# A change to a kernel

A Trainium2 kernel in raw Bass. Each change is traced through the code before it is run; then its result is given, and at the end why.

## The inputs

From the reference program:

~~~python
kernel_name = 'mk_gnn_preln_d4_gnn_r32_810ac8'
~~~

The reference program's inputs, by name, type and shape:

~~~text
x: float32 [3125, 64]
src: int32 [103125]
dst: int32 [103125]
edge_attr_64: float32 [103125, 64]
edge_attr_8: float32 [103125, 8]
edge_weight: float32 [103125]
L0_gnn_W: float32 [64, 64]
L0_gnn_a: float32 [1, 128]
L0_gnn_ln_gamma: float32 [64]
L0_gnn_ln_beta: float32 [64]
L1_gnn_Wk1: float32 [64, 64]
L1_gnn_Wk2: float32 [64, 64]
L1_gnn_Wk3: float32 [64, 576]
L1_gnn_Wv1: float32 [64, 64]
L1_gnn_Wv2: float32 [64, 64]
L1_gnn_Wv3: float32 [64, 576]
L1_gnn_W_logit: float32 [128, 4]
L1_gnn_W_out: float32 [576, 64]
L2_gnn_W: float32 [64, 64]
L2_gnn_a_src: float32 [64]
L2_gnn_a_dst: float32 [64]
L2_gnn_b: float32 [64]
L3_gnn_attn_w: float32 [128]
~~~

## The kernel

This version passes the check below. Parts that the changes do not touch are left out, as marked.

~~~python
from contextlib import ExitStack, contextmanager
import concourse.bass as bass
from concourse import mybir
P = 128
N, D, E = 3125, 64, 103125
NB = -(-N // P)
NP = NB * P
W = 808
K = 4
T = W // K
TW = K * P
S = 8
PAD_SRC, PAD_DST = NP, NP - 1
KG = 8
G, GW = W // KG, KG * P
COLS = 512
NJ = -(-N // COLS)
CROW = 3126
CSIZE = P * NB * CROW
DUMP = NP * N + 1
BEFORE = 2048.0
BIG = 1.0e30
EPS = 1e-5
HEADS = ((0, 10), (10, 28), (28, 46), (46, 64))
ORDER = (0, 2, 1, 3)
HROWS = NP + P
C_ID, C_DUMP, C_SEL, C_NID = 0, P, P + KG, P + KG + 4 * P
C_ALL = C_NID + NB
class Steps:
    def __init__(self, eng, sem):
        self.eng, self.sem, self.n, self.var = eng, sem, 0, None
    def ran(self, ins):
        ins.then_inc(self.sem, 1)
        self.n += 1
    def settle(self):
        if self.var is None:
            if self.n:
                self.eng.wait_ge(self.sem, self.n)
        else:
            self.eng.wait_ge(self.sem, self.var + self.n)
    def do(self, ins):
        self.ran(ins)
        self.settle()
    @contextmanager
    def loop(self, trips, steps):
        n = self.n
        with self.eng.Fori(0, trips) as i:
            self.var = i * steps
            yield i
            assert self.n - n == steps, (self.n - n, steps)
        self.var, self.n = None, n + trips * steps
def build(nc, x_in, src_in, dst_in, dst_before, dst_after, ea64, ea8, ew, w0, a0, gam, bet, wk1, wk2, wk3, wv1, wv2, wv3,
          wlog, wout, w2, a2s, a2d, b2, aw3, const, pair_weights, out):
    F32, BF16, I32 = mybir.dt.float32, mybir.dt.bfloat16, mybir.dt.int32
    ALU, ACT, AX = mybir.AluOpType, mybir.ActivationFunctionType, mybir.AxisListType.X
    c_flat = nc.dram_tensor("c_flat", (CSIZE, 1), F32).ap()
    c_zero_v = c_flat.rearrange("(p b f) o -> p b (f o)", p=P, b=NB)
    c_rows = c_flat[0:NP * N, :].rearrange("(b p f) o -> b p (f o)", b=NB, p=P)
    pair_rows = nc.dram_tensor("pair_rows", (G, GW), F32).ap()
    h_table = nc.dram_tensor("h_table", (HROWS, D), F32).ap()
    xs_dump = nc.dram_tensor("xs_dump", (P, W * D), F32).ap()
    hs_dump = nc.dram_tensor("hs_dump", (T, 3 * D, TW), BF16).ap()
    run_rows = nc.dram_tensor("run_rows", (P * W, D), F32).ap()
    run_v = run_rows.rearrange("(p c) f -> p (c f)", p=P)
    carry_rows = nc.dram_tensor("carry_rows", (P, D), F32).ap()
    ea64_v = ea64.rearrange("p c f -> p (c f)")
    with ExitStack() as ctx:
        def sb(name, shape, dt=F32):
            return ctx.enter_context(nc.sbuf_tensor(name, shape, dt))
        def sem(name):
            return ctx.enter_context(nc.semaphore(name))
# ... lines 72 to 99 left out
        ARENA = 29700
# ... lines 101 to 104 left out
            def __init__(self):
                self.at = 0
            def __call__(self, cols, dt=F32):
                words = cols if dt in (F32, I32) else -(-cols // 2)
                assert self.at + words <= ARENA, (self.at, words)
                v = arena[:, self.at:self.at + words]
                self.at += words
                return v if dt == F32 else v.bitcast(dt)
# ... lines 113 to 118 left out
        cb.at = NP
# ... lines 120 to 149 left out
        logit = c1(W * 4).rearrange("p (c h) -> p c h", h=4)
# ... lines 151 to 156 left out
        wl = c1(4)
        stage_at = c1.at
        def stage():
            c = Carve()
            c.at = stage_at
            return c
# ... lines 163 to 169 left out
        sht = [cw(TW, BF16) for _ in range(2)]
        ut = [cw(TW) for _ in range(2)]
        h1 = cw(TW)
        h2k = [cw(TW) for _ in range(2)]
        h2v = [cw(TW) for _ in range(2)]
        hs = [cw(3 * TW, BF16).rearrange("p (k n) -> p k n", k=3) for _ in range(2)]
        bt = [cw(TW) for _ in range(4)]
        prod = [cw(TW) for _ in range(2)]
# ... lines 178 to 209 left out
        ps = [ctx.enter_context(nc.psum_tensor(f"ps{i}", [P, COLS], F32)) for i in range(8)]
# ... lines 211 to 236 left out
        h2v_out = [sem(f"h2v_out{i}") for i in range(2)]
        tr_ps, eat_sb, u_ready, ut_ps, ut_sb = (
            sem("tr_ps"), sem("eat_sb"), sem("u_ready"), sem("ut_ps"), sem("ut_sb"))
        sh_ready, hs_ready = sem("sh_ready"), sem("hs_ready")
        h1_ps, h1_sb, h2k_ps, h2v_ps, h2k_sb, h2v_sb = (
            sem("h1_ps"), sem("h1_sb"), sem("h2k_ps"), sem("h2v_ps"), sem("h2k_sb"), sem("h2v_sb"))
        tb_ps, bt_sb, yk_ps, prod_sb, lg_ps, lg_sb = (
            sem("tb_ps"), sem("bt_sb"), sem("yk_ps"), sem("prod_sb"), sem("lg_ps"), sem("lg_sb"))
# ... lines 245 to 258 left out
        def barrier(eng, k):
            eng.drain().then_inc(phase, 1)
            eng.wait_ge(phase, 5 * k)
        def at(sem_, value, eng):
            if not (isinstance(value, int) and value <= 0):
                eng.wait_ge(sem_, value)
        def fence(eng, go):
            eng.sem_inc(go, 1)
        SLOT = {0: 0, 2: 1, 3: 2}
        PASS = {0: (0,), 2: (1, 2), 3: (3, 4)}
        block = ctx.enter_context(nc.Block())
        def over_blocks(eng, body):
            body(0, 0, 0)
            with eng.Fori(0, (NB - 1) // 2) as i:
                body(i * 2 + 1, 1, i)
                body(i * 2 + 2, 0, i + 1)
        @block.sync
        def _(sp):
# ... lines 277 to 303 left out
            def load_group(g, par, turn):
                if turn is not None:
                    sp.wait_ge(group_ready, turn)
                sp.dma_start(fb[par], pair_rows[bass.ds(g, 1), :].to_broadcast([P, GW])).then_inc(fb_in[par], 16)
            load_group(0, 0, None)
            load_group(1, 1, None)
# ... lines 310 to 314 left out
            def load_pass(used, base):
                def one(b, par):
                    sp.dma_start(ctile[par], c_rows[bass.ds(b, 1), :, :].rearrange("o p f -> (o p) f")).then_inc(c_in[par], 16)
                one(0, 0)
                one(1, 1)
                with sp.Fori(0, (NB - 3) // 2) as i:
                    for r in range(2):
                        sp.wait_ge(used, i * 2 + (base + 1 + r))
                        one(i * 2 + (2 + r), r)
                sp.wait_ge(used, base + NB - 2)
                one(NB - 1, (NB - 1) % 2)
# ... lines 326 to 340 left out
            sp.dma_start(w2v[D:P, :], wv2).then_inc(wloaded, 16)
            sp.dma_start(wl, wlog).then_inc(wloaded, 16)
            sp.dma_start(wo[4][0:D, :], wout[0:D, :]).then_inc(wloaded, 16)
            wout_v = wout[D:D * 9, :].rearrange("(d s) o -> s d o", s=S)
# ... lines 345 to 347 left out
            def p1_load(t, par):
                sp.dma_start(ea[par], ea64_v[:, bass.ds(t * (K * D), K * D)]).then_inc(ea_in[par], 16)
            def p1_stores(t, par, xs_n, h2_n):
                if xs_n is not None:
                    sp.wait_ge(gathered[par], xs_n)
                    sp.dma_start(xs_dump[:, bass.ds(t * (K * D), K * D)], xs[par]).then_inc(xs_out[par], 16)
                if h2_n is not None:
                    sp.wait_ge(hs_ready, t)
                    sp.dma_start(hs_dump[bass.ds(t - 1, 1), :, :].rearrange("o (k d) n -> (o d) k n", k=3), hs[1 - par][0:D, :, :]).then_inc(h2v_out[1 - par], 16)
            full = 2 * K * 16
            p1_load(0, 0)
            p1_load(1, 1)
            p1_stores(0, 0, full, None)
            sp.wait_ge(tr_ps, 1)
            p1_load(2, 0)
            p1_stores(1, 1, full, 1)
            with sp.Fori(0, (T - 4) // 2) as i:
                for r in range(2):
                    sp.wait_ge(tr_ps, i * 2 + (2 + r))
                    p1_load(i * 2 + (3 + r), 1 - r)
                    p1_stores(i * 2 + (2 + r), r, i * full + 2 * full, 1)
            sp.wait_ge(tr_ps, T - 2)
            p1_load(T - 1, 1)
            p1_stores(T - 2, 0, (T // 2) * full, 1)
            p1_stores(T - 1, 1, (T // 2) * full, 1)
            p1_stores(T, 0, None, 1)
            for par in range(2):
                sp.wait_ge(xs_out[par], 16 * (T // 2))
                sp.wait_ge(h2v_out[par], 16 * (T // 2))
            barrier(sp, 4)
            sp.dma_start(wedge, ew).then_inc(split_in, 16)
# ... lines 379 to 381 left out
            def p2_rows(t, par):
                sp.dma_start(xs2[par], xs_dump[:, bass.ds(t * (K * D), K * D)]).then_inc(tile_in[par], 16)
            def p2_hidden(t, par):
                for k in range(2):
                    sp.dma_start(hv[par][k], hs_dump[bass.ds(t, 1), k * D:k * D + P, :].rearrange("o p f -> (o p) f")).then_inc(hidden_in[par], 16)
            def p2_store(t, par):
                sp.wait_ge(run_sb, t + 1)
                sp.dma_start(run_v[:, bass.ds(t * (K * D), K * D)], run[par]).then_inc(run_out[par], 16)
            def p2_turn(t, par, store=True, rows=True):
                sp.wait_ge(y_ps, t * 5 - 5)
                p2_hidden(t, par)
                if store:
                    p2_store(t - 3, 1 - par)
                if rows:
                    sp.wait_ge(xa_sb, t)
                    p2_rows(t + 1, 1 - par)
# ... lines 398 to 427 left out
        def _(pool):
            pool.wait_ge(rows_ready, 1)
            for b in range(NB):
                if b >= 2:
                    pool.wait_ge(row_counted, b - 1)
                pool.indirect_dma_start(out=found[b % 2], out_offset=None, in_=dst_in,
                                        in_offset=bass.IndirectOffsetOnAxis(ap=row_i[:, b:b + 1], axis=0)).then_inc(row_found[b % 2], 16)
            pool.wait_ge(c_zeroed, 16 * NB)
            def scatter(g, par):
                pool.wait_ge(group_ready, g + 1)
                if not isinstance(g, int):
                    fence(pool, pool_go)
                for k in range(KG):
                    pool.indirect_dma_start(out=c_flat, out_offset=bass.IndirectOffsetOnAxis(ap=cidx[par][:, k:k + 1], axis=0),
                                            in_=count[par][:, k:k + 1], in_offset=None,
                                            compute_op=ALU.add, oob_is_err=True).then_inc(scattered, 16)
                pool.wait_ge(scattered, (g + 1) * (16 * KG))
# ... lines 445 to 455 left out
            def p1_gather(t, par, n):
# ... lines 457 to 465 left out
                for k in range(2 * K):
                    to = (xs, xd)[k // K][par]
                    pool.indirect_dma_start(out=to[:, (k % K) * D:(k % K + 1) * D], out_offset=None, in_=h_table,
                                            in_offset=bass.IndirectOffsetOnAxis(ap=gidx[par][:, k:k + 1], axis=0)).then_inc(gathered[par], 16)
            p1_gather(0, 0, None)
            p1_gather(1, 1, None)
# ... lines 472 to 499 left out
            for b in range(NB):
                pool.indirect_dma_start(out=got_a[:, b, :], out_offset=None, in_=run_rows,
                                        in_offset=bass.IndirectOffsetOnAxis(ap=end_i[:, b:b + 1], axis=0)).then_inc(sums_in, 16)
            pool.wait_ge(carry_out, 16)
            for b in range(NB):
                pool.indirect_dma_start(out=got_b[:, b, :], out_offset=None, in_=carry_rows,
                                        in_offset=bass.IndirectOffsetOnAxis(ap=row_i[:, b:b + 1], axis=0)).then_inc(sums_in, 16)
            barrier(pool, 8)
            for k in range(2):
                def shift(b, par, i):
                    pool.wait_ge(arg_ready, b + (1 + NB * (1 + k)))
                    pool.tensor_tensor(mask[par], mask[par], m_row[:, 0:N], ALU.subtract).then_inc(shifted, 1)
                pool.wait_ge(mrow_ready, k + 1)
                over_blocks(pool, shift)
                barrier(pool, 9 + k)
        @block.tensor
        def _(pe):
# ... lines 517 to 520 left out
            for k in range(2):
                last = pe.transpose(ps[1 + k][0:D, 0:D], wtmp[:, k, :], ident[0:D, 0:D])
            last.then_inc(setup_a, 1)
            pe.wait_ge(setup_d, 5)
            pe.matmul(ps[3][0:D, 0:2], wtmp[:, 0, :], vtmp[:, 0, :], start=True, stop=True)
            pe.matmul(ps[4][0:D, 0:2], wtmp[:, 2, :], vtmp[:, 1, :], start=True, stop=True).then_inc(setup_a, 1)
            pe.wait_ge(setup_d, 6)
            def node_stage(k, layer):
                slot = SLOT[layer]
                pe.wait_ge(h_ready, layer + 1)
                for b in range(NB):
                    last = pe.transpose(ps[b // 4][0:D, (b % 4) * P:(b % 4 + 1) * P], h[:, b, :], ident)
                    if b % 4 == 3 or b == NB - 1:
                        last.then_inc(ht_ps, 1)
                pe.wait_ge(ht_sb, NJ * (k + 1))
                for b in range(NB):
                    last = pe.matmul(ps[b // 7][:, (b % 7) * (D + 2):(b % 7 + 1) * (D + 2)], ht[:, b * P:(b + 1) * P], main[:, slot, :],
                                     start=True, stop=True)
                    if b % 7 == 6 or b == NB - 1:
                        last.then_inc(proj_ps, 1)
                for j in range(NJ):
                    if j == 4:
                        pe.wait_ge(proj_sb, 4 * (k + 1))
                    n = min(COLS, NP - j * COLS)
                    pe.matmul(ps[(4 + j) % 8][:, 0:n], vrep[:, slot, :], ht[:, j * COLS:j * COLS + n], start=True, stop=True).then_inc(brow_ps, 1)
            def sums(base, rows):
                def body(b, par, i):
                    pe.wait_ge(p_ready, b + (base + 1))
                    if not isinstance(b, int):
                        fence(pe, pe_go)
                    for j in range(NJ):
                        n = min(COLS, N - j * COLS)
                        last = pe.matmul(ps[j][0:rows, 0:n], lw[par][:, 0:rows], ptile[par][:, j * COLS:j * COLS + n],
                                         start=isinstance(b, int) and b == 0, stop=isinstance(b, int) and b == NB - 1)
                    last.then_inc(pv_done, 1)
                body(0, 0, 0)
                with pe.Fori(0, (NB - 3) // 2) as i:
# ... lines 558 to 561 left out
            def back(k, rows):
                pe.wait_ge(ot_sb, NJ * (k + 1))
                pe.wait_ge(ot_clear, k + 1)
                for b in range(NB):
                    last = pe.transpose(ps[b // 7][:, (b % 7) * rows:(b % 7 + 1) * rows], ot[0:rows, b * P:(b + 1) * P], ident[0:rows, 0:rows])
                    if b % 7 == 6 or b == NB - 1:
                        last.then_inc(agg_ps, 1)
            node_stage(0, 0)
            barrier(pe, 1)
            sums(0, D)
            back(0, D)
            barrier(pe, 2)
            barrier(pe, 3)
            pe.wait_ge(weights_in, 1)
            def p1(t, par, front, heavy, late, n):
                q = 1 - par
                wait = lambda s_, v: at(s_, v, pe)
                def guard():
                    if not isinstance(t, int):
                        fence(pe, pe_go)
                def tb(j):
                    wait(bt_sb, (t - 1) * 4 + j - 1)
                    if j == 0:
                        wait(ut_sb, t * 2)
                    guard()
                    pe.matmul(ps[5 + j % 2][:, :], sel[:, j, :], sht[q], start=True, stop=True).then_inc(tb_ps, 1)
                def kmm(j):
                    wait(bt_sb, (t - 1) * 4 + j + 1)
                    guard()
                    last = pe.matmul(ps[7][D:P, :], k3[j], bt[j], start=j == 0, stop=j == 3)
                    if j == 3:
                        last.then_inc(yk_ps, 1)
                if late:
                    wait(prod_sb, t - 1)
                    guard()
                    for c in range(K):
                        last = pe.matmul(ps[7][:, ORDER[c] * 4:(ORDER[c] + 1) * 4], prod[par][:, c * P:(c + 1) * P], wl, start=True, stop=True)
                    last.then_inc(lg_ps, 1)
                if heavy:
                    tb(0)
                    tb(1)
                if front:
                    pe.wait_ge(ea_in[par], n * 16)
                    wait(eat_sb, t)
                    guard()
                    for g in range(2):
                        last = pe.transpose(ps[0][:, g * P:(g + 1) * P], ea[par][:, g * P:(g + 1) * P], ident)
                    last.then_inc(tr_ps, 1)
                if heavy:
                    wait(lg_sb, t - 1)
                    wait(prod_sb, t - 1)
                    wait(h2k_sb, t)
                    guard()
                    pe.matmul(ps[7][0:D, :], k3[4], h2k[q], start=True, stop=True)
                    kmm(0)
                    tb(2)
                if front:
                    wait(eat_sb, t + 1)
                    wait(h1_sb, t)
                    guard()
                    for g in range(2):
                        last = pe.matmul(ps[2][:, g * 256:(g + 1) * 256], w1[g], eat[par], start=True, stop=True)
                    last.then_inc(h1_ps, 1)
                if heavy:
                    kmm(1)
                    tb(3)
                if front:
                    wait(u_ready, t + 1)
                    wait(sh_ready, t + 1)
                    wait(ut_sb, t * 2)
                    guard()
                    shp = ps[0][0:24, 256:512].bitcast(BF16)
                    for c in range(K):
                        pe.transpose(shp[:, c * P:(c + 1) * P], shcur[par][:, ORDER[c], :], ident_b[:, :])
                    for c in range(K):
                        last = pe.transpose(ps[1][:, c * P:(c + 1) * P], u[par][:, ORDER[c] * P:(ORDER[c] + 1) * P], ident)
                    last.then_inc(ut_ps, 1)
                if heavy:
                    kmm(2)
                if front:
                    wait(h1_sb, t + 1)
                    wait(h2k_sb, t)
                    guard()
                    pe.matmul(ps[3][:, :], w2kk, h1, start=True, stop=True).then_inc(h2k_ps, 1)
                    wait(h2v_sb, t)
                    guard()
                    pe.matmul(ps[4][0:D, :], w2v, h1, start=True, stop=True).then_inc(h2v_ps, 1)
                if heavy:
                    kmm(3)
            p1(0, 0, True, False, False, 1)
            p1(1, 1, True, True, False, 1)
            p1(2, 0, True, True, True, 2)
            p1(3, 1, True, True, True, 2)
            with pe.Fori(0, (T - 4) // 2) as i:
                for r in range(2):
                    p1(i * 2 + (4 + r), r, True, True, True, i + 3)
            p1(T, 0, False, True, True, None)
            p1(T + 1, 1, False, False, True, None)
            barrier(pe, 4)
            def flip(n, out_rows, src, cols):
                pe.wait_ge(chain_d, n)
                pe.transpose(out_rows, src, ident[0:cols, 0:cols]).then_inc(chain_p, 1)
            base = 0
            flip(base + 1, ps[0][0:4, 0:P], repl[:, 0:4], P)
            flip(base + 2, ps[1][0:4, 0:P], repl[:, 4:8], P)
            for k in range(4):
                flip(base + 3 + 2 * k, ps[2][0:4, 0:P], tail4[:, :], P)
                lo = 0 if k % 2 == 0 else 1
                flip(base + 4 + 2 * k, ps[3][:, 0:4], chainr[0:4, lo:lo + P], 4)
            barrier(pe, 5)
            barrier(pe, 6)
            def p2(t, par, front, heavy, late, n=None):
                q = 1 - par
                wait = lambda s_, v: at(s_, v, pe)
                def guard():
                    if not isinstance(t, int):
                        fence(pe, pe_go)
                def tb(j):
                    wait(dt_sb, (t - 1) * 4 + j - 1)
                    guard()
                    pe.matmul(ps[3 + j % 2][:, :], sel[:, j, :], sht2[q], start=True, stop=True).then_inc(tv_ps, 1)
                def y(j):
                    wait(vt_sb, (t - 1) * 5 + j - 1)
                    guard()
                    rows = P if j < 4 else D
                    for k in range(3):
                        last = pe.matmul(ps[5 + (j + q) % 2][0:rows, :], v3[j][k][:, 0:rows], hv[q][k // 2], start=k == 0, stop=k == 2)
                    last.then_inc(y_ps, 1)
                def om(j):
                    half = j % 2 * D
                    src = vt[j]
                    return pe.matmul(ps[7][half:half + D, :], wo[j], src, start=j < 2, stop=j > 2)
                if heavy:
                    wait(sh_sb, t)
                    tb(0)
                    tb(1)
                    pe.wait_ge(hidden_in[q], n)
                    y(0)
                if late:
                    wait(vt_sb, (t - 1) * 5)
                    guard()
                    om(2)
                    om(3)
# ... lines 705 to 707 left out
                if front:
# ... lines 709 to 717 left out
                    for c in range(K):
                        last = pe.transpose(ps[0][:, c * P:(c + 1) * P], xa[par][:, ORDER[c] * P:(ORDER[c] + 1) * P], ident)
                    last.then_inc(xa_ps, 1)
                if heavy:
                    tb(2)
                    tb(3)
                if late:
# ... lines 725 to 727 left out
                    for c in range(K):
                        last = pe.matmul(ps[2][:, ORDER[c] * D:(ORDER[c] + 1) * D], msgt[:, c * P:(c + 1) * P], fold[:, :], start=True, stop=True)
                    last.then_inc(msgx_ps, 1)
                if heavy:
                    y(2)
# ... lines 733 to 753 left out
            for k, layer in enumerate((2, 3)):
                node_stage(1 + k, layer)
                pe.wait_ge(maxed, NB * (k + 1))
                for b in range(NB):
                    last = pe.transpose(ps[b // 4][:, (b % 4) * P:(b % 4 + 1) * P], big_m[:, b * P:(b + 1) * P], ident)
                    if b % 4 == 3 or b == NB - 1:
                        last.then_inc(mt_ps, 1)
                pe.wait_ge(mt_sb, NJ * (k + 1))
                for j in range(NJ):
# ... lines 763 to 770 left out
        def _(act):
            def deviation(n):
                act.wait_ge(ln_var, n)
                act.activation(stat[:, 3, :], stat[:, 2, :], ACT.Sqrt, bias=eps[:, :], scale=1.0 / D).then_inc(ln_std, 1)
            def node_stage(k):
                for j in range(NJ):
                    n = min(COLS, NP - j * COLS)
                    act.wait_ge(ht_ps, NJ * k + j + 1)
                    act.activation(ht[:, j * COLS:j * COLS + n], ps[j][0:D, 0:n], ACT.Copy).then_inc(ht_sb, 1)
                for j in range(NJ):
                    n = min(COLS, NP - j * COLS)
                    act.wait_ge(brow_ps, NJ * k + j + 1)
                    act.activation(brow[:, j * COLS:j * COLS + n], ps[(4 + j) % 8][:, 0:n], ACT.Copy).then_inc(brow_sb, 1)
            def mask_of(q):
                def body(b, par, i, free):
                    act.wait_ge(c_in[par], (i + (1 + (13 if par == 0 else 12) * q)) * 16)
                    if not (isinstance(b, int) and b < 2):
                        act.wait_ge(free[0], b + free[1])
                    act.activation(mask[par], ctile[par], ACT.Relu, bias=big[:, :], scale=-BIG).then_inc(masked, 1)
                return body
            def exps(base, src_sem, bias):
                def body(b, par, i):
                    act.wait_ge(src_sem, b + (1 if bias else base + 1 - NB))
                    at(pv_done, b + (base - 1), act)
                    if bias:
                        act.activation(ptile[par], mask[par], ACT.Exp, bias=mx[par][:, 2:3]).then_inc(exp_ready, 1)
                    else:
                        act.activation(ptile[par], mask[par], ACT.Exp).then_inc(exp_ready, 1)
                return body
            def evac(k, rows):
                act.wait_ge(pv_done, NB * (k + 1))
                for j in range(NJ):
                    n = min(COLS, N - j * COLS)
                    act.activation(ot[0:rows, j * COLS:j * COLS + n], ps[j][0:rows, 0:n], ACT.Copy).then_inc(ot_sb, 1)
            deviation(1)
            node_stage(0)
            barrier(act, 1)
            m0, e0 = mask_of(0), exps(0, arg_ready, True)
            used = (exp_ready, -1)
            m0(0, 0, 0, used)
            m0(1, 1, 0, used)
            e0(0, 0, 0)
            m0(2, 0, 1, used)
            e0(1, 1, 0)
            with act.Fori(0, (NB - 3) // 2) as i:
                m0(i * 2 + 3, 1, i + 1, used)
                e0(i * 2 + 2, 0, i + 1)
                m0(i * 2 + 4, 0, i + 2, used)
                e0(i * 2 + 3, 1, i + 1)
            e0(NB - 1, 0, 12)
            evac(0, D)
            deviation(2)
            deviation(3)
            barrier(act, 2)
            barrier(act, 3)
            act.wait_ge(setup_p, 1)
            def components(t, par):
                at(ut_ps, t - 1, act)
                act.activation(shcur[par][:, :, :], split[:, bass.ds(t * K, K), :], ACT.Copy).then_inc(sh_ready, 1)
            def p1(t, par, ahead=True):
                wait = lambda s_, v: at(s_, v, act)
                wait(tr_ps, t + 1)
                wait(h1_ps, t - 1)
                act.activation(eat[par], ps[0][:, 0:256], ACT.Copy).then_inc(eat_sb, 1)
                wait(h1_ps, t + 1)
                wait(h2v_ps, t)
                act.activation(h1, ps[2][:, :], ACT.Gelu_apprx_tanh).then_inc(h1_sb, 1)
                wait(ut_ps, t + 1)
                wait(prod_sb, t - 1)
                act.activation(ut[par], ps[1][:, :], ACT.Copy).then_inc(ut_sb, 1)
                wait(tb_ps, (t - 1) * 4)
                act.activation(sht[par][0:24, :], ps[0][0:24, 256:512].bitcast(BF16), ACT.Copy).then_inc(ut_sb, 1)
                wait(h2k_ps, t + 1)
                wait(yk_ps, t - 1)
                act.activation(h2k[par], ps[3][:, :], ACT.Gelu_apprx_tanh).then_inc(h2k_sb, 1)
                wait(h2v_ps, t + 1)
                wait(hs_ready, t - 1)
                act.activation(h2v[par][0:D, :], ps[4][0:D, :], ACT.Gelu_apprx_tanh).then_inc(h2v_sb, 1)
                if ahead:
                    components(t + 1, 1 - par)
            components(0, 0)
            p1(0, 0)
            p1(1, 1)
            with act.Fori(0, (T - 4) // 2) as i:
                for r in range(2):
                    p1(i * 2 + (2 + r), r)
            p1(T - 2, 0)
            p1(T - 1, 1, False)
            barrier(act, 4)
            act.wait_ge(act_q, 1)
            act.activation(logit, logit, ACT.Exp).then_inc(act_a, 1)
            act.wait_ge(act_q, 2)
            act.activation(logit, logit, ACT.Sqrt).then_inc(act_a, 1)
            barrier(act, 5)
            barrier(act, 6)
            act.wait_ge(setup_p, 2)
            def p2(t, par, front, late):
                wait = lambda s_, v: at(s_, v, act)
                if late:
                    wait(msg_ps, t - 1)
                    wait(msgx_ps, t - 2)
                    act.activation(msgt, ps[7][:, :], ACT.Copy).then_inc(msg_sb, 1)
                if front:
                    wait(xa_ps, t + 1)
                    wait(tv_ps, (t - 1) * 4)
                    act.activation(sht2[par][0:24, :], ps[1][D:D + 24, 0:256].bitcast(BF16), ACT.Copy).then_inc(sh_sb, 1)
                    wait(dt_sb, (t - 1) * 4)
                    act.activation(xat[par], ps[0][:, :], ACT.Copy).then_inc(xat_sb, 1)
                    wait(vt_sb, (t - 1) * 5)
                    act.activation(x0t[par][0:D, :], ps[1][0:D, :], ACT.Copy).then_inc(xat_sb, 1)
            p2(0, 0, True, False)
            p2(1, 1, True, False)
            p2(2, 0, True, True)
            p2(3, 1, True, True)
            with act.Fori(0, (T - 4) // 2) as i:
                for r in range(2):
                    p2(i * 2 + (4 + r), r, True, True)
            p2(T, 0, False, True)
            p2(T + 1, 1, False, True)
            barrier(act, 7)
            barrier(act, 8)
            for k, layer in enumerate((2, 3)):
# ... lines 893 to 896 left out
                def body(b, par, i):
                    ma(b, par, i, used)
# ... lines 899 to 904 left out
                for j in range(NJ):
                    n = min(COLS, NP - j * COLS)
                    act.wait_ge(mrow_ps, NJ * k + j + 1)
                    act.activation(big_m[:, j * COLS:j * COLS + n], ps[j][:, 0:n], ACT.Copy).then_inc(mrow_sb, 1)
                over_blocks(act, exps(NB * (1 + k), shifted, False))
                evac(1 + k, D + 1)
                if layer == 3:
# ... lines 912 to 915 left out
        def _(dve):
            st = Steps(dve, dve_steps)
            do, ran, settle = st.do, st.ran, st.settle
            V = nc.vector
            def signal(s_):
                dve.drain().then_inc(s_, 1)
# ... lines 922 to 983 left out
            def bc(v):
                return v.rearrange("p (b o) -> p b o", o=1).to_broadcast([P, NB, D])
            def norm(src, dest, n, relu=0):
                do(V.tensor_reduce(out=stat[:, 0, :], in_=src, op=ALU.add, axis=AX))
                do(V.tensor_scalar(stat[:, 1, :], stat[:, 0, :], 1.0 / D, None, ALU.mult))
                do(V.tensor_tensor(dest, src, bc(stat[:, 1, :]), ALU.subtract))
                do(V.tensor_tensor(tmp_n[:, :, :], dest, dest, ALU.mult))
                V.tensor_reduce(out=stat[:, 2, :], in_=tmp_n[:, :, :], op=ALU.add, axis=AX).then_inc(ln_var, 1)
                dve.wait_ge(ln_std, n)
                do(V.reciprocal(out=stat[:, 0, :], in_=stat[:, 3, :]))
                do(V.tensor_tensor(dest, dest, bc(stat[:, 0, :]), ALU.mult))
                if relu:
                    V.tensor_scalar(dest, dest, 0.0, None, ALU.max).then_inc(h_ready, 1)
                    dve.wait_ge(h_ready, relu)
            def node_stage(k, layer):
                norm(x[:, :, :], h[:, :, :], (1, 3, 4, 5)[layer], layer + 1)
                for g in range(4):
                    n = min(7, NB - 7 * g)
                    dve.wait_ge(proj_ps, 4 * k + g + 1)
                    V.tensor_copy(out=proj[:, 7 * g:7 * g + n, :], in_=ps[g][:, 0:n * (D + 2)].rearrange("p (b f) -> p b f", b=n)).then_inc(proj_sb, 1)
                dve.wait_ge(proj_sb, 4 * (k + 1))
                dve.wait_ge(brow_sb, NJ * (k + 1))
# ... lines 1006 to 1045 left out
            def l0_back(b, par, i):
                at(pv_done, b - 1, dve)
                dve.wait_ge(exp_ready, b + 1)
                m = mx[par]
                ran(V.scalar_tensor_tensor(ptile[par], ptile[par], 1.0, ctile[par], ALU.mult, ALU.mult, accum_out=m[:, 3:4]))
                settle()
                do(V.tensor_scalar(m[:, 1:2], m[:, 3:4], 0.0, m[:, 3:4], ALU.is_equal, ALU.add))
                do(V.reciprocal(out=m[:, 1:2], in_=m[:, 1:2]))
                V.tensor_scalar(lw[par][:, 0:D], proj[:, bass.ds(b, 1), 0:D].rearrange("p b f -> p (b f)"), m[:, 1:2], None, ALU.mult).then_inc(p_ready, 1)
            l0_front(0, 0, 0)
            l0_front(1, 1, 0)
# ... lines 1057 to 1065 left out
            def collect(k, rows):
                for g in range(4):
                    n = min(7, NB - 7 * g)
                    dve.wait_ge(agg_ps, 4 * k + g + 1)
                    ran(V.tensor_copy(out=agg[:, 7 * g:7 * g + n, 0:rows], in_=ps[g][:, 0:n * rows].rearrange("p (b f) -> p b f", b=n)))
                settle()
            def row_bc(v):
                return v.rearrange("p (o f) -> p o f", o=1).to_broadcast([P, NB, D])
            def clear_tail(k):
                dve.wait_ge(pv_done, NB * (k + 1))
                V.memset(ot[:, N:NP], 0.0).then_inc(ot_clear, 1)
# ... lines 1077 to 1086 left out
            def split_components(n, squared):
                dve.wait_ge(split_in, n)
                if squared:
                    do(V.tensor_tensor(sh, sh, sh, ALU.mult))
                v, r = (a.rearrange("p (c s) -> p c s", s=S) for a in (sh, rest))
                do(V.tensor_copy(out=split[:, :, 0:S], in_=v))
                do(V.tensor_tensor(r, v, split[:, :, 0:S], ALU.subtract))
                do(V.tensor_copy(out=split[:, :, S:2 * S], in_=r))
                do(V.tensor_tensor(split[:, :, 2 * S:3 * S], r, split[:, :, S:2 * S], ALU.subtract))
            for k, v in enumerate((srci, dsti)):
                ran(V.tensor_copy(out=gidx_all[:, :, k * K:(k + 1) * K], in_=v[:, :].rearrange("p (t k) -> p t k", k=K)))
            split_components(16, True)
            barrier(dve, 3)
            dve.wait_ge(wloaded, 16 * (11 + 21))
            for j in range(4):
                for half in range(2):
                    cols = wk3n[half * D:(half + 1) * D, D:9 * D].rearrange("p (d s) -> p d s", s=S)[:, :, 2 * j + half]
                    ran(V.tensor_copy(out=k3[j][half * D:(half + 1) * D, :], in_=cols))
                    cols = wv3n[:, D:9 * D].rearrange("p (d s) -> p d s", s=S)[:, :, 2 * j + half]
                    ran(V.tensor_copy(out=v3f[:, j, half * D:(half + 1) * D], in_=cols))
            ran(V.tensor_copy(out=k3[4][0:D, :], in_=wk3n[0:D, 0:D]))
            for half in range(2):
                ran(V.tensor_copy(out=v3f[:, 4, half * D:(half + 1) * D], in_=wv3n[:, 0:D]))
            do(V.tensor_tensor(fold[:, :], ident[:, 0:D], ident[:, D:P], ALU.add))
            for j in range(5):
                do(V.tensor_copy(out=v3[j][0], in_=v3f[:, j, :]))
                do(V.tensor_tensor(v3r[:, j, :], v3f[:, j, :], v3[j][0], ALU.subtract))
                do(V.tensor_copy(out=v3[j][1], in_=v3r[:, j, :]))
                do(V.tensor_tensor(v3[j][2], v3r[:, j, :], v3[j][1], ALU.subtract))
                do(V.tensor_copy(out=v3[j][2][D:P, :], in_=v3[j][0][D:P, :]))
            signal(weights_in)
            def both(t, par, n):
                dve.wait_ge(gathered[par], n)
                at(ut_ps, t - 1, dve)
                a, b_ = (v[par].rearrange("p (c o f) -> p c o f", c=K, o=1).to_broadcast([P, K, 2, D]) for v in (xs, xd))
                V.tensor_tensor(u[par].rearrange("p (c o f) -> p c o f", c=K, o=2), a, b_, ALU.mult).then_inc(u_ready, 1)
            def p1(t, par, heavy, late, n=None, m=None):
                q = 1 - par
                wait = lambda s_, v: at(s_, v, dve)
                def times(j):
                    wait(tb_ps, (t - 1) * 4 + j + 1)
                    wait(h2k_sb, t)
                    wait(yk_ps, t - 1)
                    V.tensor_tensor(bt[j], ps[5 + j % 2][:, :], h2k[q], ALU.mult).then_inc(bt_sb, 1)
                if heavy:
                    times(0)
                    times(1)
                if late:
                    wait(lg_ps, t - 1)
                    V.tensor_scalar(logit[:, bass.ds((t - 2) * K, K), :], ps[7][:, 0:4 * K].rearrange("p (c h) -> p c h", h=4),
                                    1.0, None, ALU.mult).then_inc(lg_sb, 1)
                if heavy:
                    times(2)
                    times(3)
                    hid, mid, high, low = h2v[q][0:D, :], *(hs[q][0:D, k, :] for k in range(3))
                    wait(h2v_sb, t)
                    if m is not None:
                        dve.wait_ge(h2v_out[q], m)
                    do(V.tensor_copy(out=high, in_=hid))
                    do(V.tensor_tensor(hid, hid, high, ALU.subtract))
                    do(V.tensor_copy(out=mid, in_=hid))
                    V.tensor_tensor(low, hid, mid, ALU.subtract).then_inc(hs_ready, 1)
                    wait(yk_ps, t)
                    wait(ut_sb, t * 2)
                    wait(lg_ps, t - 2)
                    V.tensor_tensor(prod[q], ps[7][:, :], ut[q], ALU.mult).then_inc(prod_sb, 1)
                if n is not None:
                    both(t + 1, q, n)
            full = 2 * K * 16
            both(0, 0, full)
            both(1, 1, full)
            p1(1, 1, True, False, 2 * full)
            p1(2, 0, True, True, 2 * full)
            p1(3, 1, True, True, 3 * full, 16)
            with st.loop((T - 6) // 2, 6) as i:
                p1(i * 2 + 4, 0, True, True, i * full + 3 * full, i * 16 + 16)
                p1(i * 2 + 5, 1, True, True, i * full + 4 * full, i * 16 + 32)
            p1(T - 2, 0, True, True, T // 2 * full, 16 * (T // 2 - 2))
            p1(T - 1, 1, True, True, None, 16 * (T // 2 - 1))
            p1(T, 0, True, True, None, 16 * (T // 2 - 1))
            p1(T + 1, 1, False, True)
            barrier(dve, 4)
            exchange = [0]
            def flipped():
                exchange[0] += 1
                signal(chain_d)
                dve.wait_ge(chain_p, exchange[0])
            dve.wait_ge(split_in, 32)
            ran(V.tensor_scalar(repl[:, 0:4], ones[:, 0:4], nfull[:, 0:1], None, ALU.mult))
            ran(V.tensor_scalar(repl[:, 4:8], ones[:, 0:4], nfull[:, 1:2], None, ALU.mult))
            flipped()
            ran(V.tensor_copy(out=gate_f[0:4, :], in_=ps[0][0:4, 0:P]))
            flipped()
            ran(V.tensor_copy(out=gate_b[0:4, :], in_=ps[1][0:4, 0:P]))
            ran(V.tensor_scalar(gate, same_prev[:, :], -1.0, BIG, ALU.add, ALU.mult))
            ran(V.tensor_scalar(last_of, same_next[:, :], -1.0, 1.0, ALU.mult, ALU.add))
            settle()
            do(V.tensor_scalar(gate_m[:, :], gate_f[0:4, :], -1.0, BIG, ALU.add, ALU.mult))
            def segments(gates, chain_gates, first, op0, op1):
                for hd in range(4):
                    do(V.tensor_tensor_scan(scan, gates, logit[:, :, hd], first, op0, op1))
                    do(V.tensor_copy(out=tail4[:, hd:hd + 1], in_=scan[:, W - 1:W]))
                flipped()
                ran(V.memset(chainr[0:4, 0:1], first))
                ran(V.tensor_copy(out=carry_row, in_=ps[2][0:4, 0:P]))
                settle()
                do(V.tensor_tensor_scan(chainr[0:4, 1:P + 1], chain_gates, carry_row, first, op0, op1))
                flipped()
                do(V.tensor_copy(out=carry4[:, :], in_=ps[3][:, 0:4]))
                for hd in range(4):
                    do(V.tensor_tensor_scan(fwd[hd], gates, logit[:, :, hd], carry4[:, hd:hd + 1], op0, op1))
                    do(V.tensor_tensor(fwd[hd], fwd[hd], last_of, ALU.mult))
                    do(V.tensor_tensor_scan(scan[:, ::-1], same_next[:, ::-1], fwd[hd][:, ::-1], 0.0, ALU.mult, ALU.add))
# ... lines 1200 to 1210 left out
            def per_edge(v):
                return v.rearrange("p (c o) -> p c o", o=1).to_broadcast([P, W, 4])
            carry_row = gate_c[:, :]
            segments(gate, gate_m[:, :], -BIG, ALU.add, ALU.max)
            V.tensor_tensor(logit, logit, seg, ALU.subtract).then_inc(act_q, 1)
            dve.wait_ge(act_a, 1)
            do(V.tensor_tensor(logit, logit, per_edge(wedge), ALU.mult))
            segments(same_prev[:, :], gate_f[0:4, :], 0.0, ALU.mult, ALU.add)
            do(V.scalar_tensor_tensor(seg, seg, 0.0, seg, ALU.is_equal, ALU.add))
            do(V.reciprocal(out=seg, in_=seg))
            do(V.tensor_tensor(logit, logit, seg, ALU.mult))
            V.tensor_scalar(logit, logit, 0.0, None, ALU.max).then_inc(act_q, 1)
            barrier(dve, 5)
            split_components(48, False)
            barrier(dve, 6)
            do(V.memset(run[1], 0.0))
            def p2(t, par, heavy, late, n):
                q = 1 - par
                wait = lambda s_, v: at(s_, v, dve)
                def rows(j):
                    wait(tv_ps, (t - 1) * 4 + j + 1)
                    wait(xat_sb, t * 2)
                    wait(vt_sb, (t - 1) * 5 + j - 1)
                    V.tensor_tensor(dt_[j % 2], ps[3 + j % 2][:, :], xat[q], ALU.mult).then_inc(dt_sb, 1)
                def values(j):
                    wait(y_ps, (t - 1) * 5 + j + 1)
                    wait(dt_sb, (t - 1) * 4 + min(j, 3) + 1)
                    wait(half_ps if j < 2 else msg_ps, t - 1)
                    if j == 4 and isinstance(t, int):
                        dve.wait_ge(setup_p, 2)
                    if j < 4:
                        V.tensor_tensor(vt[j], ps[5 + (j + q) % 2][:, :], dt_[j % 2], ALU.mult).then_inc(vt_sb, 1)
                    else:
                        V.tensor_tensor(vt[4][0:D, :], ps[5 + q][0:D, :], x0t[q][0:D, :], ALU.mult).then_inc(vt_sb, 1)
# ... lines 1245 to 1292 left out
            for k, layer in enumerate((2, 3)):
# ... lines 1294 to 1297 left out
                def score(b):
                    return proj[:, bass.ds(b, 1), D:D + 1].rearrange("p b f -> p (b f)")
                def largest(b, par, i):
                    dve.wait_ge(masked, b + (1 + NB * (1 + k)))
                    at(maxed, b + NB * k, dve)
                    V.scalar_tensor_tensor(big_m[:, 0:N], mask[par], score(b), big_m[:, 0:N], ALU.subtract, ALU.max,
                                           reverse0=True).then_inc(maxed, 1)
# ... lines 1305 to 1319 left out
                signal(mrow_ready)
                def front(b, par, i):
                    at(exp_ready, b + (NB * (1 + k) - 1), dve)
                    do(V.scalar_tensor_tensor(mask[par], big_m[:, 0:N], score(b), brow[:, 0:N], ALU.min, ALU.add))
                    V.scalar_tensor_tensor(mask[par], mask[par], slope, mask[par], ALU.mult, ALU.max).then_inc(arg_ready, 1)
                def rear(b, par, i):
                    q = PASS[layer][1]
                    dve.wait_ge(exp_ready, b + (1 + NB * (1 + k)))
                    dve.wait_ge(c_in[par], (i + (1 + (13 if par == 0 else 12) * q)) * 16)
                    at(pv_done, b + (NB * (1 + k) - 1), dve)
                    ran(V.tensor_tensor(ptile[par], ptile[par], ctile[par], ALU.mult))
                    V.tensor_scalar(lw[par][:, 0:D], proj[:, bass.ds(b, 1), 0:D].rearrange("p b f -> p (b f)"), 1.0, None, ALU.mult).then_inc(p_ready, 1)
                front(0, 0, 0)
                with st.loop((NB - 1) // 2, 4) as i:
# ... lines 1334 to 1347 left out
                else:
                    V.tensor_scalar(h[:, :, :], agg[:, :, 0:D], 0.0, None, ALU.min).then_inc(act_q, 1)
                    dve.wait_ge(act_a, 3)
                    do(V.tensor_scalar(tmp_n[:, :, :], tmp_n[:, :, :], -1.0, None, ALU.add))
# ... lines 1352 to 1357 left out
_INPUTS = ("x", "src", "dst", "dst_before", "dst_after", "edge_attr_64", "edge_attr_8", "edge_weight",
# ... lines 1359 to 1362 left out
def kernel(**inputs):
# ... lines 1364 to 1367 left out
    def rows(a, fill, shape):
        a = np.asarray(a)
        full = np.full((P * W,) + a.shape[1:], fill, a.dtype)
        full[:E] = a
        return full.reshape(shape)
# ... lines 1373 to 1395 left out
    for name in _INPUTS:
        a = np.ascontiguousarray(arrays[name])
        feed[f"in_{name}"] = a
        args.append(nc.dram_tensor(f"in_{name}", a.shape, mybir.dt.from_np(a.dtype), kind="ExternalInput").ap())
    out = nc.dram_tensor("out", (N, D), mybir.dt.float32, kind="ExternalOutput").ap()
# ... lines 1401 to 1403 left out
~~~

## The check

Each version is built for the chip and then run in the instruction-level simulator with its race detector on. The run must end, and the outputs must be finite and agree with the reference within bounds. A version can fail by a data race, a semaphore race, a deadlock, NaN or inf, wrong values, a read of memory that it has not written, or a refusal by the build. The simulator fills memory that was never written with NaN and refuses most reads of bytes that still belong to an earlier tile.

## Change 1, to the kernel above

~~~diff
--- before.py
+++ after.py
@@ -591,24 +591,26 @@
                     last = pe.matmul(ps[7][D:P, :], k3[j], bt[j], start=j == 0, stop=j == 3)
                     if j == 3:
                         last.then_inc(yk_ps, 1)
-                if late:
-                    wait(prod_sb, t - 1)
-                    guard()
-                    for c in range(K):
-                        last = pe.matmul(ps[7][:, ORDER[c] * 4:(ORDER[c] + 1) * 4], prod[par][:, c * P:(c + 1) * P], wl, start=True, stop=True)
-                    last.then_inc(lg_ps, 1)
                 if heavy:
                     tb(0)
                     tb(1)
+                if late:
+                    wait(prod_sb, t - 1)
+                    wait(lg_sb, t - 2)
+                    wait(eat_sb, min(t, T) if isinstance(t, int) else t)
+                    guard()
+                    for c in range(K):
+                        last = pe.matmul(ps[0][:, 256 + ORDER[c] * 4:256 + (ORDER[c] + 1) * 4], prod[par][:, c * P:(c + 1) * P], wl, start=True, stop=True)
+                    last.then_inc(lg_ps, 1)
                 if front:
                     pe.wait_ge(ea_in[par], n * 16)
                     wait(eat_sb, t)
+                    wait(lg_sb, t - 2)
                     guard()
                     for g in range(2):
                         last = pe.transpose(ps[0][:, g * P:(g + 1) * P], ea[par][:, g * P:(g + 1) * P], ident)
                     last.then_inc(tr_ps, 1)
                 if heavy:
-                    wait(lg_sb, t - 1)
                     wait(prod_sb, t - 1)
                     wait(h2k_sb, t)
                     guard()
@@ -629,8 +631,9 @@
                     wait(u_ready, t + 1)
                     wait(sh_ready, t + 1)
                     wait(ut_sb, t * 2)
+                    wait(h2v_sb, t)
                     guard()
-                    shp = ps[0][0:24, 256:512].bitcast(BF16)
+                    shp = ps[4][D:D + 24, 0:256].bitcast(BF16)
                     for c in range(K):
                         pe.transpose(shp[:, c * P:(c + 1) * P], shcur[par][:, ORDER[c], :], ident_b[:, :])
                     for c in range(K):
@@ -643,11 +646,12 @@
                     wait(h2k_sb, t)
                     guard()
                     pe.matmul(ps[3][:, :], w2kk, h1, start=True, stop=True).then_inc(h2k_ps, 1)
-                    wait(h2v_sb, t)
+                if heavy:
+                    kmm(3)
+                if front:
+                    wait(ut_sb, t * 2 + 2)
                     guard()
                     pe.matmul(ps[4][0:D, :], w2v, h1, start=True, stop=True).then_inc(h2v_ps, 1)
-                if heavy:
-                    kmm(3)
             p1(0, 0, True, False, False, 1)
             p1(1, 1, True, True, False, 1)
             p1(2, 0, True, True, True, 2)
@@ -839,7 +843,7 @@
                 wait(prod_sb, t - 1)
                 act.activation(ut[par], ps[1][:, :], ACT.Copy).then_inc(ut_sb, 1)
                 wait(tb_ps, (t - 1) * 4)
-                act.activation(sht[par][0:24, :], ps[0][0:24, 256:512].bitcast(BF16), ACT.Copy).then_inc(ut_sb, 1)
+                act.activation(sht[par][0:24, :], ps[4][D:D + 24, 0:256].bitcast(BF16), ACT.Copy).then_inc(ut_sb, 1)
                 wait(h2k_ps, t + 1)
                 wait(yk_ps, t - 1)
                 act.activation(h2k[par], ps[3][:, :], ACT.Gelu_apprx_tanh).then_inc(h2k_sb, 1)
@@ -1133,7 +1137,8 @@
                     times(1)
                 if late:
                     wait(lg_ps, t - 1)
-                    V.tensor_scalar(logit[:, bass.ds((t - 2) * K, K), :], ps[7][:, 0:4 * K].rearrange("p (c h) -> p c h", h=4),
+                    wait(tr_ps, min(t + 1, T) if isinstance(t, int) else t + 1)
+                    V.tensor_scalar(logit[:, bass.ds((t - 2) * K, K), :], ps[0][:, 256:256 + 4 * K].rearrange("p (c h) -> p c h", h=4),
                                     1.0, None, ALU.mult).then_inc(lg_sb, 1)
                 if heavy:
                     times(2)
~~~

### Trace

1. The hunks in order.
- PE `late` block: moved after `tb(0)`, `tb(1)`. Its output goes from `ps[7]` columns 0..15 to `ps[0]` columns 256..271, with new waits `lg_sb` t-2 and `eat_sb` t, clipped at T.
- PE `front`: the transposes into `ps[0][:, 0:256]` also wait `lg_sb` t-2.
- PE `heavy`: `wait(lg_sb, t - 1)` is removed before the `ps[7][0:D]` matmul.
- PE `shp`: moves from `ps[0][0:24, 256:512]` to `ps[4][D:D + 24, 0:256]`, with a new wait `h2v_sb` t.
- PE tail: `kmm(3)` moves before the `w2v` matmul. That matmul waits `ut_sb` 2t+2 instead of `h2v_sb` t.
- ACT: the `sht` copy reads `ps[4]`.
- DVE: the logit copy reads `ps[0][:, 256:272]` and also waits `tr_ps` t+1, clipped at T.

2. Do the clipped counts reach their values? W = 808 and K = 4, so T = 202. `tr_ps` and `eat_sb` each end at 202. PE runs p1(0..3), then a loop with t = 4..201, then integers 202 and 203, where `min(t, T)` gives 202. DVE's loop has (202-6)/2 = 98 trips, t = 4..199, so `tr_ps` is asked for at most 200. The integers 200..203 ask for 201, 202, 202, 202. All are reachable.

3. Is `ps[7]` safe without the `lg_sb` wait? In `p1` its remaining writers are `k3[4]` (partitions 0..63) and `kmm` (64..127); its reader is `prod`. `wait(prod_sb, t - 1)` still precedes `k3[4]`, so tile t-1's read has ended. The `kmm` group starts at j = 0 in quadrants 2 and 3, while `k3[4]` starts in 0 and 1, so neither clears the other's bits. This closes.

4. Is `prod[par]` overwritten before the later logit matmul? At DVE t, `prod[q]` is written after `wait(lg_ps, t - 2)`. The last reader of that buffer is PE p1(t-1), which raises `lg_ps` to t-2. At t = 5 that is `lg_ps` 3, raised by PE p1(4). The order holds.

5. Does `shp` in `ps[4]` meet the h2v traffic? PE waits `h2v_sb` t, so ACT has read tile t-1's `ps[4][0:D]`; it also waits `ut_sb` 2t, so tile t-1's `sht` copy has ended. The `w2v` matmul then waits `ut_sb` 2t+2, raised by `act.activation(sht[par][0:24, :], ps[4][D:D + 24, 0:256]`. Each TensorE write is therefore separated from each ACT read of the bank. The 512 bf16 columns fill 256 words, an aligned run of even length, and partition 64 is a column-tile start. The operand is legal and written before it is read.

6. Can the new PE tail deadlock? At t = 4 PE waits `ut_sb` 10. ACT p1(4) needs `ut_ps` 5, raised earlier in this PE turn; `prod_sb` 3, already required by the PE `late` block; and `tb_ps` 12, finished in PE p1(3). `kmm(3)` needs `bt_sb` 16, from DVE p1(4) `times(3)`. That needs `tb_ps` 16, `h2k_sb` 4, `yk_ps` 3, `lg_ps` 3 and `tr_ps` 5, all issued earlier. None needs the `w2v` matmul of tile 4.

7. Can DVE's new `tr_ps` wait form a cycle through SP? Tile 4's transposes need its `ea` load, which SP issues after `p1_stores(2, ...)`, hence after `hs_ready` 2. DVE p1(2) raises that, two turns before DVE p1(4). At t = 201, load 201 follows `p1_stores(199, ...)` and `hs_ready` 199. No cycle appears. The body of `p1_gather` is partly left out and is not judged.

8. Are TensorE writes into `ps[0]` separated from both readers? At t = 4 the logit matmul waits `lg_sb` 2 and `eat_sb` 4, so DVE's turn-3 read and ACT's tile-3 read have ended. The transposes follow on the same queue. DVE's turn-4 read waits `tr_ps` 5, after those transposes. PE next writes `ps[0]` at t = 5, after `lg_sb` 3 and `eat_sb` 5. Every write-to-read pair is ordered. The logit columns 256..271 do not overlap the transposes' 0..255, and nothing there accumulates across instructions.

9. What orders the two readers of `ps[0]`? ACT p1(4) reads after `wait(tr_ps, t + 1)`, which is 5, and `wait(h1_ps, t - 1)`, which is 3:
`act.activation(eat[par], ps[0][:, 0:256], ACT.Copy)`.
DVE p1(4) reads columns 256..271 after `lg_ps` 3 and the same `tr_ps` 5. DVE does not wait `eat_sb` 5, and ACT does not wait `lg_sb` 3.

An indirect order is sought. ACT's copy needs nothing from DVE turn 4. DVE reaches its copy after `times(1)`, which needs `h2k_sb` 4 from ACT's previous turn, and nothing from ACT turn 4. No path exists in either direction.

The same holds at t = 2 (`tr_ps` 3 releases both) and at every turn to 201. At t = 202 DVE waits only `tr_ps` 202, so ACT's tile-201 copy may be involved; PE's logit matmul there waited `eat_sb` 202 and DVE follows `lg_ps`, so that turn is ordered.

10. Does a read against a read matter? The bytes are disjoint, so no value is overwritten in memory. The Trainium skill's PSUM page states that ScalarE and VectorE reading one bank and quadrant at once raise `PSUM_COLLISION`, at disjoint columns too, and that colliding reads return wrong data. Both reads cover all four quadrants of `ps[0]`. Before the change, logits lay in `ps[7]`, read by DVE alone, and `ps[0]` was read by ACT alone, so this pair is new.

Would they overlap in time? One semaphore value releases both. ACT may still be in its previous GELU, so an overlap is likely but not certain on each turn. How strictly the check treats two reads is not settled by any printed line.

11. Weighing: counts, deadlock paths, write ordering and operand legality all close. One fault stays open: the unordered ACT and DVE reads of bank `ps[0]`, first possible at t = 2. The forecast is a PSUM bank conflict between those reads, with considerable doubt, because no write is involved. If read pairs are allowed, the version should pass. The riskiest write, the `w2v` matmul into `ps[4]`, is closed by `wait(ut_sb, t * 2 + 2)`.

Verdict before the run: it fails with a data race (chance of passing: 47 in 100).

### Result

The version failed with a data race.

~~~text
PsumBankConflict: PSUM bank conflict (core 0): Activation READ(ps0) and the earlier DVE READ(ps0) both use PSUM bank 0, partitions 0-31, and nothing orders them: the earlier instruction is DVE instruction #1681 and engine Activation is only synchronized with DVE instructions through #1677.
Prior Instruction I-4027 : DVE TensorScalarPtr wait:S[tr_ps]>=3 out=[dt.float32@arena_set:[[29700, 128], [1, 16]]] in=[dt.float32@ps0_set+256:[[512, 128], [1, 16]], 1] op0=AluOpType.mult reverse0=False op1=AluOpType.bypass reverse1=False apply_transpose=False is_tensor_scalar_addr=False is_scalar_tensor_tensor=False is_tensor_tensor_scan=False negate_second_output=False  update:S[lg_sb]++1
Current Instruction I-2786 : ACT Activation wait:S[h1_ps]>=R[Activation_tmp_2783] out=[dt.float32@arena_set+17924:[[29700, 128], [1, 256]]] in=[dt.float32@ps0_set:[[512, 128], [1, 256]], 0, 1, 0] func=ActivationFunctionType.Copy  update:S[eat_sb]++1
~~~

## Trying a fix

Steps 9 and 10 found this fault. DVE #1681, released by `tr_ps` 3, is the turn-2 logit read; the Activation instruction is the `eat` copy. DVE must wait `eat_sb` t+1, which already implies `tr_ps` t+1; PE's `lg_sb` wait guards the next copy.

~~~diff
--- before.py
+++ after.py
@@ -1138,5 +1138,5 @@
                 if late:
                     wait(lg_ps, t - 1)
-                    wait(tr_ps, min(t + 1, T) if isinstance(t, int) else t + 1)
+                    wait(eat_sb, min(t + 1, T) if isinstance(t, int) else t + 1)
                     V.tensor_scalar(logit[:, bass.ds((t - 2) * K, K), :], ps[0][:, 256:256 + 4 * K].rearrange("p (c h) -> p c h", h=4),
                                     1.0, None, ALU.mult).then_inc(lg_sb, 1)
~~~

DVE's read at turn t now follows ACT's tile-t copy. ACT's next copy follows transposes that wait `lg_sb` t-1, so both directions are ordered. ACT's copy needs `tr_ps` t+1 and work of turn t-1, never DVE turn t, so no cycle is seen. `eat_sb` ends at 202, and the clip keeps turns 202 and 203 reachable. A second fault in the moved `ps[4]` traffic or in left-out lines is the remaining risk, and it looks small. Chance of passing: 88 in 100.

The patched version passed the check.

The pass confirms that ordering DVE's logit copy behind ACT's `eat` copy clears the report; the patched version was not run on a chip. The patch cures the fault and gives up the overlap of those two reads. "DVE must wait" overstates it: making ACT's `eat` copy wait for `lg_sb` t-1 would also order the pair, and no cycle shows in the printed lines, but that was not run.

## Why change 1 failed

The deciding rule is that a read against a read on one PSUM bank and quadrant counts when the two are on different engines. The check's message shows that it applies this rule, in agreement with the PSUM page. In `p1` before the change, the logits lay in `ps[7]`, which ACT does not read, so no order between these two copies was needed.

A chip would be harmed whenever the reads overlap: the Trainium skill measured such ScalarE and VectorE reads raising `PSUM_COLLISION` and mostly returning wrong data, even at disjoint columns. Whether they overlap in this kernel on a chip was not measured.

The trace in hindsight. The forecast was right. Step 9 decided it, and its account of turns 201 and 202 recounts correctly.

Step 3 is false in "so tile t-1's read has ended": `prod_sb` t-1 is raised by DVE turn t-1, which multiplies tile t-2. The wait still protects `ps[7]`.

Step 10's "`ps[0]` was read by ACT alone" holds inside `p1`, but not in the whole kernel; DVE reads it elsewhere, as in `in_=ps[0][0:4, 0:P]`. The same limit holds for step 10's "`ps[7]`, read by DVE alone": in `p2` ACT reads that bank in `act.activation(msgt, ps[7][:, :], ACT.Copy)`.

The open doubt in steps 10 and 11, whether two reads count, is settled: they do. Step 7 left the partly printed `p1_gather` unjudged. The patched version passed, so the check found no second fault behind this one.

To carry over. When a result moves into a PSUM bank that another engine reads, check every pair of accesses by different engines to that bank and quadrant for an order, reads against reads and disjoint columns included. One producer count that releases both readers does not order them.
